# A change to a kernel

A Trainium2 kernel in raw Bass. Each change is traced through the code before it is run; then its result is given, and at the end why.

## The inputs

From the reference program:

~~~python
kernel_name = 'mk_flamingo_gated_d2_seqx_r4_a4b20e'
~~~

The reference program's inputs, by name, type and shape:

~~~text
x: float32 [16, 256, 256]
ctx_1024: float32 [16, 256, 256]
itok_BxSx2_0_63: int32 [16, 256, 2]
mask_Bx1xSxS2_ik1: int32 [16, 1, 256, 256]
g_xattn: float32 [2]
g_ffn: float32 [2]
L0_xattn_Wq: float32 [256, 256]
L0_xattn_bq: float32 [256]
L0_xattn_Wk: float32 [256, 256]
L0_xattn_bk: float32 [256]
L0_xattn_Wv: float32 [256, 256]
L0_xattn_bv: float32 [256]
L0_xattn_Wp: float32 [256, 256]
L0_xattn_bp: float32 [256]
L0_ffn_gate_w: float32 [8, 256]
L0_ffn_gate_bias: float32 [8]
L0_ffn_w1: float32 [8, 512, 256]
L0_ffn_w2: float32 [8, 256, 512]
L0_ffn_w3: float32 [8, 512, 256]
L0_ffn_sw1: float32 [512, 256]
L0_ffn_sw2: float32 [256, 512]
L0_ffn_sw3: float32 [512, 256]
L1_xattn_W_q: float32 [256, 1024]
L1_xattn_b_q: float32 [1024]
L1_xattn_W_k: float32 [256, 1024]
L1_xattn_b_k: float32 [1024]
L1_xattn_W_v: float32 [256, 1024]
L1_xattn_b_v: float32 [1024]
L1_xattn_W_o: float32 [1024, 256]
L1_xattn_b_o: float32 [256]
L1_ffn_clip_x: float32 [1]
L1_ffn_clip_down: float32 [1]
L1_ffn_w_gate: float32 [704, 256]
L1_ffn_w_up: float32 [704, 256]
L1_ffn_w_down: float32 [256, 704]
~~~

## The kernel

This version passes the check below. Parts that the changes do not touch are left out, as marked.

~~~python
import concourse.bass as bass
from concourse import mybir
from contextlib import ExitStack
import math
import numpy as np
F32 = mybir.dt.float32
F16 = mybir.dt.float16
BF16 = mybir.dt.bfloat16
I32 = mybir.dt.int32
U32 = mybir.dt.uint32
ACT = mybir.ActivationFunctionType
ALU = mybir.AluOpType
AX = mybir.AxisListType
B, S, D = 16, 256, 256
P = 128
TILES = B * S // P
KD = D // P
# ... lines 18 to 21 left out
    def __init__(self, sem, per, start=1):
        self.sem, self.per, self.start = sem, per, start
    def wait(self, eng, b, k):
        eng.wait_ge(self.sem, b * self.per + k + self.start)
class Chain:
    def __init__(self, sem, per):
        self.sem, self.per = sem, per
# ... lines 29 to 36 left out
class Scope:
    taken = []
    def __init__(self, nc, ctx, tag):
        self.nc, self.ctx, self.tag = nc, ctx, tag
    def sb(self, name, shape, dt=F32):
        return self.ctx.enter_context(self.nc.sbuf_tensor(f"{self.tag}_{name}", shape, dt))
    def ps(self, name, shape, dt=F32):
        return self.ctx.enter_context(self.nc.psum_tensor(f"{self.tag}_{name}", shape, dt))
    def sem(self, name):
        sem = self.nc.alloc_semaphore(f"{self.tag}_{name}")
        Scope.taken.append(sem)
        return sem
# ... lines 49 to 55 left out
def end_of_part(nc):
    nc.clear_and_free_semaphores(list(Scope.taken))
    Scope.taken.clear()
    nc.all_engine_barrier()
def three_products(nc, out, a_hi, a_lo, b_hi, b_lo, chunks):
    n = 0
    last = None
    for kt in range(chunks):
        for a, b in ((a_hi, b_hi), (a_hi, b_lo), (a_lo, b_hi)):
            last = nc.tensor.matmul(out, a(kt), b(kt), start=(n == 0), stop=(n == 3 * chunks - 1))
            n += 1
    return last
def setup_phase(nc, ctx, X, x_d, itok_d, g_x_d, g_f_d, consts):
    ident, ident16, identb, is0, not0, cosT, sinT, gates = consts
    s = Scope(nc, ctx, "su")
# ... lines 71 to 86 left out
    with nc.Block() as block:
# ... lines 88 to 113 left out
        def _(dve):
# ... lines 115 to 123 left out
            link(nc.vector.tensor_scalar(turns[:], turns[:], ROUND, None, ALU.subtract))
# ... lines 125 to 140 left out
            sv = sinT[:].rearrange("p t (c i j) -> p t c i j", c=2, i=2)
            for i in range(2):
                link(nc.vector.tensor_copy(cv[:, :, :, i, :], cs[:]))
                link(nc.vector.tensor_scalar(sv[:, :, :, i, :], sn[:], 2.0 * i - 1.0, None, ALU.mult))
        @block.scalar
        def _(act):
            act.wait_ge(g_in, 32)
            nc.scalar.activation(gates[:], graw[:], ACT.Tanh)
# ... lines 149 to 157 stand in the diff
    r = s.sb("r", [P, TILES])
    stats_done, steps, var_ready, root_ready = s.sem("stats_done"), s.sem("steps"), s.sem("var_ready"), s.sem("root_ready")
# ... lines 160 to 169 stand in the diff
                ch.link(dve, ins)
            link(nc.vector.tensor_tensor(dm[:], st[:, :, 1], st[:, :, 4], ALU.subtract))
            link(nc.vector.tensor_tensor(mean[:], st[:, :, 1], st[:, :, 4], ALU.add))
            link(nc.vector.tensor_scalar(mean[:], mean[:], 0.5, None, ALU.mult))
            link(nc.vector.tensor_tensor(dm[:], dm[:], dm[:], ALU.mult))
            link(nc.vector.tensor_tensor(v[:], st[:, :, 2], st[:, :, 5], ALU.add))
            link(nc.vector.tensor_scalar(v[:], v[:], 1.0 / D, EPS, ALU.mult, ALU.add))
            link(nc.vector.scalar_tensor_tensor(v[:], dm[:], 0.25, v[:], ALU.mult, ALU.add))
            dve.sem_inc(var_ready, 1)
            dve.wait_ge(root_ready, 1)
            link(nc.vector.reciprocal(r[:], t[:]))
            link(nc.vector.tensor_tensor(dm[:], r[:], r[:], ALU.mult))
            link(nc.vector.tensor_tensor(dm[:], dm[:], v[:], ALU.mult))
            link(nc.vector.tensor_scalar(dm[:], dm[:], -0.5, 1.5, ALU.mult, ALU.add))
            link(nc.vector.tensor_tensor(rstd[:], r[:], dm[:], ALU.mult))
        @block.scalar
        def _(act):
            act.wait_ge(var_ready, 1)
# ... lines 188 to 214 stand in the diff
    def turn(n):
        for plan in plans:
            for do in plan.get(n, []):
                do()
    return [lambda n=n: turn(n) for n in range(turns)]
def pipeline(eng, front, back):
    def run(steps_front, steps_back):
        for k in range(max(len(steps_front), len(steps_back))):
# ... lines 223 to 227 left out
    with eng.Fori(0, B // 2 - 1) as i:
# ... lines 229 to 233 left out
def attention0(nc, ctx, X, mean, rstd, ctxT_d, w_d, bias_d, consts):
    ident, ident16, identb, is0, not0, cosT, sinT, gates = consts
    s = Scope(nc, ctx, "a0")
    dh = D // H
    W = {n: (s.sb(f"w{n}h", [P, KD * D], F16), s.sb(f"w{n}l", [P, KD * D], F16)) for n in "qkvp"}
    bias = s.sb("bias", [P, 4, D])
    with ExitStack() as c2:
        load_split(nc, c2, "w0", [(w_d[n].rearrange("(k p) n -> p k n", p=P), W[n][0][:], W[n][1][:]) for n in "qkvp"], KD * D)
    Wv = {n: tuple(t[:].rearrange("p (k n) -> p k n", k=KD) for t in W[n]) for n in "qkvp"}
    GW = 64
# ... lines 244 to 247 left out
    xn = s.sb("xn", [P, 2, D])
# ... lines 249 to 252 left out
    Qst, Kst = s.sb("Qst", [P, 2, H, GW]), s.sb("Kst", [P, 2, H, GW])
    Qst16 = s.sb("Qst16", [P, 2, H, GW], F16)
# ... lines 255 to 273 left out
    xn_ready, x_hi, x_lo = s.counter("xn_ready", 1), s.counter("x_hi", 1), s.counter("x_lo", 1)
# ... lines 275 to 288 left out
    def front_order(steps, scores, last, ahead=[]):
# ... lines 290 to 294 left out
    with nc.Block() as block:
        @block.sync
        def _(sp):
            for i, n in enumerate("qkvp"):
                sp.dma_start(bias[:, i, :], bias_d[n].partition_broadcast(P)).then_inc(consts_in, 16)
            src = ctxT_d.rearrange("(k p) t -> p k t", p=P)
            with sp.Fori(0, B) as b:
                ctx_lo.wait(sp, b, 0)
                sp.dma_start(ctxin[:], src[:, :, bass.ts(b, S)]).then_inc(ctx_in.sem, 16)
        @block.gpsimd
        def _(pool):
# ... lines 306 to 312 left out
            with pool.Fori(0, B) as b:
                ctx_hi.wait(pool, b, 1)
                nc.gpsimd.tensor_tensor(cl[:], ctxin[:], ch[:], ALU.subtract).then_inc(ctx_lo.sem, 1)
        CLEARED = 14
        @block.tensor
        def _(pe):
# ... lines 319 to 325 left out
            def front(b, par):
# ... lines 327 to 332 left out
                def inputs():
                    xn_ready.wait(pe, b, 1)
# ... lines 335 to 422 left out
        def _(act):
            act.wait_ge(cleared, CLEARED)
            def context_high(b, first):
# ... lines 426 to 428 left out
                nc.scalar.activation(ch[:], ctxin[:], ACT.Copy).then_inc(ctx_hi.sem, 1)
            def ahead(b):
                return [lambda: context_high(b + 1, False)] if not isinstance(b, int) or b < B - 1 else []
            def front(b, par):
                def inputs():
                    f_full.wait(act, b, 1)
                    nc.scalar.activation(xh[:].rearrange("p k t -> p (k t)"), pF[0][:], ACT.Copy).then_inc(x_hi.sem, 1)
# ... lines 436 to 442 left out
                def q32_copies():
                    for q in range(4):
                        f_full.wait(act, b, 11 + q)
                        nc.scalar.activation(Q32[par][:, 2 * q:2 * q + 2, :].rearrange("p a t -> p (a t)"), pF[q % 2][:],
                                             ACT.Copy).then_inc(q32_ready.sem, 1)
                return front_order([inputs, none, k_copies], None, q32_copies, ahead(b))
            def back(b, par):
# ... lines 450 to 454 left out
                def finish():
                    g_full.wait(act, b, 3)
                    nc.scalar.activation(oh[:].rearrange("p k t -> p (k t)"), pG[:], ACT.Copy).then_inc(o_hi.sem, 1)
# ... lines 458 to 461 left out
        def _(dve):
# ... lines 463 to 466 left out
            def normalised(b, first):
# ... lines 468 to 473 left out
                last.then_inc(xn_ready.sem, 1)
            def ahead(b):
                return [lambda: normalised(b + 1, False)] if not isinstance(b, int) or b < B - 1 else []
            def front(b, par):
# ... lines 478 to 493 left out
                def inputs():
                    front_steps.begin(b)
                    x_hi.wait(dve, b, 1)
                    nc.vector.tensor_tensor(xl[:].rearrange("p k t -> p (k t)"), pF[0][:], xh[:].rearrange("p k t -> p (k t)"),
                                            ALU.subtract).then_inc(x_lo.sem, 1)
# ... lines 499 to 529 left out
                def q16_copies():
                    for q in range(2):
                        f_full.wait(dve, b, 9 + q)
                        src = pF[q % 2][:].bitcast(F16)
# ... lines 534 to 547 left out
            def back(b, par):
# ... lines 549 to 553 left out
                def normalise():
                    back_steps.begin(b)
                    for j in range(2):
                        g_full.wait(dve, b, j + 1)
                        sums = pG[:].rearrange("p (h r) -> p h r", r=32)
                        back_steps.link(dve, nc.vector.reciprocal(rec[:, j, :], sums[:, :, dh]))
                        nc.vector.tensor_tensor(heads(O[:, j, :]), sums[:, :, 0:dh], rec[:, j:j + 1, :].rearrange("p a h -> p h a").broadcast_to([P, H, dh]),
                                                ALU.mult).then_inc(o_ready.sem, 1)
                def low():
                    o_hi.wait(dve, b, 1)
                    nc.vector.tensor_tensor(ol[:].rearrange("p k t -> p (k t)"), pG[:], oh[:].rearrange("p k t -> p (k t)"),
                                            ALU.subtract).then_inc(o_lo.sem, 1)
# ... lines 566 to 577 left out
def attention1(nc, ctx, X, mean, rstd, ctxT_d, mask_d, maskT_d, w_d, bias_d, consts):
# ... lines 579 to 584 left out
    W = {n: (s.sb(f"w{n}h", [P, KD * INNER], F16), s.sb(f"w{n}l", [P, KD * INNER], F16)) for n in "qkvo"}
# ... lines 586 to 593 left out
    xn = s.sb("xn", [P, 2, D])
# ... lines 595 to 622 left out
    xn_ready, x_hi, x_lo = s.counter("xn_ready", 1), s.counter("x_hi", 1), s.counter("x_lo", 1)
# ... lines 624 to 636 left out
    def front_order(first, keys, values, queries, scores, last, more={}):
        def jobs(turns, job):
# ... lines 639 to 641 left out
    with nc.Block() as block:
        @block.sync
        def _(sp):
# ... lines 645 to 648 left out
            src = ctxT_d.rearrange("(k p) t -> p k t", p=P)
            mq = mask_d.rearrange("(t p) k -> p t k", p=P)
            mk = maskT_d.rearrange("(t p) q -> p t q", p=P)
            with sp.Fori(0, B) as b:
                ctx_lo.wait(sp, b, 0)
                sp.dma_start(ctxin[:], src[:, :, bass.ts(b, S)]).then_inc(ctx_in.sem, 16)
                masks.wait(sp, b, 0)
                sp.dma_start(maskin[:, 0, :, :], mq[:, bass.ds(2 * b, 2), :]).then_inc(mask_in.sem, 16)
                sp.dma_start(maskin[:, 1, :, :], mk[:, bass.ds(2 * b, 2), :]).then_inc(mask_in.sem, 16)
        @block.gpsimd
        def _(pool):
# ... lines 660 to 668 left out
            def context_low(b):
                ctx_hi.wait(pool, b, 1)
                nc.gpsimd.tensor_tensor(cl[:], ctxin[:], ch[:], ALU.subtract).then_inc(ctx_lo.sem, 1)
# ... lines 672 to 675 left out
            def back(b, par):
                def low(p2):
                    o_hi.wait(pool, b, p2 + 1)
                    nc.gpsimd.tensor_tensor(ol[:, p2, :], ON[:, p2 % 2, :], oh[:, p2, :], ALU.subtract).then_inc(o_lo.sem, 1)
# ... lines 680 to 684 left out
        def _(pe):
            pe.wait_ge(cleared, CLEARED)
            def front(b, par):
# ... lines 688 to 694 left out
                def inputs():
                    xn_ready.wait(pe, b, 1)
# ... lines 697 to 736 left out
            def back(b, par):
# ... lines 738 to 757 left out
                def project(p2):
                    o_lo.wait(pe, b, p2 + 1)
                    for j in range(2):
                        ts = slice(j * P, (j + 1) * P)
# ... lines 762 to 787 left out
        def _(act):
            act.wait_ge(cleared, CLEARED)
            act.wait_ge(consts_in, 64)
            def context_high(b, first):
# ... lines 792 to 794 left out
                nc.scalar.activation(ch[:], ctxin[:], ACT.Copy).then_inc(ctx_hi.sem, 1)
            def ahead(b):
                return [lambda: context_high(b + 1, False)] if not isinstance(b, int) or b < B - 1 else []
            def front(b, par):
                def inputs():
                    f_full.wait(act, b, 1)
                    nc.scalar.activation(xh[:].rearrange("p k t -> p (k t)"), pF[0][:], ACT.Copy).then_inc(x_hi.sem, 1)
# ... lines 802 to 818 left out
            def back(b, par):
# ... lines 820 to 824 left out
                def evacuate(p2):
                    pv_full.wait(act, b, p2 + 1)
                    on_ready.wait(act, b, max(p2 - 1, 0))
                    nc.scalar.activation(OS[p2 % 2][:], pO[:], ACT.Copy).then_inc(pv_out.sem, 1)
                def high(p2):
                    on_ready.wait(act, b, p2 + 1)
                    if p2 == 0:
                        g_full.wait(act, b, 0)
                    nc.scalar.activation(oh[:, p2, :], ON[:, p2 % 2, :], ACT.Copy).then_inc(o_hi.sem, 1)
                return spread(18, {ST[p2]: [lambda p2=p2: exps(p2)] for p2 in range(PAIRS)},
                              {PV[p2]: [lambda p2=p2: evacuate(p2)] for p2 in range(PAIRS)},
                              {PV[p2] + 2: [lambda p2=p2: high(p2)] for p2 in range(PAIRS)})
# ... lines 837 to 839 left out
        def _(dve):
            dve.wait_ge(cleared, CLEARED)
            dve.wait_ge(consts_in, 64)
            def normalised(b, first):
                if not first:
                    f_full.wait(dve, b, 1 - f_full.per)
                for j in range(2):
                    t = 2 * b + j
                    last = nc.vector.tensor_scalar(xn[:, j, :], X[:, bass.ds(t, 1), :].rearrange("p a d -> p (a d)"),
                                                   mean[:, bass.ds(t, 1)], rstd[:, bass.ds(t, 1)], ALU.subtract, ALU.mult)
                last.then_inc(xn_ready.sem, 1)
            def ahead(b):
                return [lambda: normalised(b + 1, False)] if not isinstance(b, int) or b < B - 1 else []
            def front(b, par):
                def inputs():
                    x_hi.wait(dve, b, 1)
                    nc.vector.tensor_tensor(xl[:].rearrange("p k t -> p (k t)"), pF[0][:], xh[:].rearrange("p k t -> p (k t)"),
                                            ALU.subtract).then_inc(x_lo.sem, 1)
# ... lines 858 to 861 left out
                def keys(q):
                    k_hi.wait(dve, b, q + 1)
                    for a in range(2):
                        p2 = 2 * q + a
                        for h in range(2):
                            r = slice(64 * h, 64 * h + 64)
                            last = nc.vector.scalar_tensor_tensor(KL[par][h][r, p2, :], pF[(1 + q) % 2][r, a * S:(a + 1) * S],
                                                                  bqk[r, 1, p2:p2 + 1], KH[par][h][r, p2, :], ALU.add, ALU.subtract)
# ... lines 870 to 875 left out
                def queries(q):
                    q_hi.wait(dve, b, q + 1)
                    for a in range(2):
                        p2 = 2 * q + a
                        last = nc.vector.scalar_tensor_tensor(QL[par][:, p2, :], pF[(9 + q) % 2][:, a * S:(a + 1) * S],
                                                              bqk[:, 0, p2:p2 + 1], QH[par][:, p2, :], ALU.add, ALU.subtract)
# ... lines 882 to 888 left out
                def negate():
# ... lines 890 to 893 left out
                    neg_steps.link(dve, nc.vector.tensor_tensor(nR[:], nM[:], NM[:, :, 0, :], ALU.subtract))
                    neg_steps.link(dve, nc.vector.tensor_copy(NM[:, :, 1, :], nR[:]))
                    nc.vector.tensor_tensor(NM[:, :, 2, :], nR[:], NM[:, :, 1, :], ALU.subtract).then_inc(neg_parts.sem, 1)
                    neg_steps.end()
                return front_order([inputs], keys, values, queries, maxima, [negate], {8: [make_masks, *ahead(b)]})
            def back(b, par):
# ... lines 900 to 912 left out
                def finish():
# ... lines 914 to 916 left out
                    xb = X[:, bass.ds(2 * b, 2), :].rearrange("p t d -> p (t d)")
# ... lines 918 to 924 left out
NE, TOPK, F0 = 8, 2, 512
FK = F0 // P
SLOT_TILES = TOPK * TILES + NE
def moe_router(nc, ctx, X, mean, rstd, XT, gwh, gwl, rows_d, L, consts):
    s = Scope(nc, ctx, "mr")
    xn = [s.sb(f"xn{i}", [P, D]) for i in range(2)]
    row = [s.sb(f"row{i}", [P, 2, D], F16) for i in range(2)]
    pX = [s.ps(f"pX{i}", [P, 2, KD, P], F16) for i in range(2)]
    pL = [s.ps(f"pL{i}", [P, NE]) for i in range(2)]
    xn_ready, hi_ready, lo_ready = s.counter("xn_ready", 1), s.counter("hi_ready", 1), s.counter("lo_ready", 1)
    xt_full, xt_ready, l_full, l_out = s.counter("xt_full", 1), s.counter("xt_ready", 1), s.counter("l_full", 1), s.counter("l_out", 1)
    stored = [s.counter(f"stored{i}", 16) for i in range(2)]
    rows = rows_d.rearrange("(t p) d -> t p d", p=P)
    with nc.Block() as block:
        @block.sync
        def _(sp):
            with sp.Fori(0, TILES // 2) as i:
                for q in range(2):
                    t = 2 * i + q
                    lo_ready.wait(sp, t, 1)
                    sp.dma_start(rows[bass.ds(t, 1), :, :].rearrange("a p d -> (a p) d"), row[q][:].rearrange("p a d -> p (a d)"))\
                        .then_inc(stored[q].sem, 16)
            for q in range(2):
# ... lines 948 to 989 stand in the diff
    TE = [P, TILES, NE]
    gb = s.sb("gb", [P, NE])
    mx, sm = s.sb("mx", [P, TILES]), s.sb("sm", [P, TILES])
    sc, bi, tmp, cand = s.sb("sc", TE), s.sb("bi", TE), s.sb("tmp", TE), s.sb("cand", TE)
    oh = [s.sb(f"oh{k}", TE) for k in range(TOPK)]
    w = s.sb("w", [P, TOPK, TILES])
    picked = s.sb("picked", TE, BF16)
    eidx_i, eidx = s.sb("eidx_i", TE, I32), s.sb("eidx", TE)
    before, ones = s.sb("before", [P, P], BF16), s.sb("ones", [P, P], BF16)
# ... lines 999 to 1005 left out
    posf = s.sb("posf", [P, TOPK, TILES])
# ... lines 1007 to 1011 left out
    NB = 4
# ... lines 1013 to 1022 left out
    with nc.Block() as block:
        @block.sync
        def _(sp):
            sp.dma_start(gb[:], gb_d.partition_broadcast(P)).then_inc(gb_in, 16)
# ... lines 1027 to 1031 left out
        def _(pool):
# ... lines 1033 to 1044 left out
            def scatter(i, first):
                for q in range(NB):
                    k, half = q % TOPK, q // TOPK
                    t = 2 * i + half
                    if not first:
                        scattered[q].wait(pool, i, 0)
                    nc.gpsimd.tensor_copy(idx[q][:], POS[:, k, bass.ds(t, 1)]).then_inc(copied, 1)
                    nc.gpsimd.tensor_copy(val[q][:], tok[:, bass.ds(t, 1)]).then_inc(copied, 1)
# ... lines 1053 to 1058 left out
            with pool.Fori(1, TILES * TOPK // NB) as i:
                scatter(i, False)
            for q in range(NB):
                scattered[q].wait(pool, TILES * TOPK // NB, 0)
# ... lines 1063 to 1076 left out
        def _(dve):
# ... lines 1078 to 1086 left out
            for dst, src in ((eidx, eidx_i), (steps, steps_i), (sid, sid_i), (tok, tok_i)):
                link(V.tensor_copy(dst[:], src[:]))
            link(V.reduce_max(mx[:], L[:], AX.X))
            V.tensor_tensor(tmp[:], L[:], over_e(mx[:]), ALU.subtract).then_inc(exp_in, 1)
# ... lines 1091 to 1095 left out
            for k in range(TOPK):
# ... lines 1097 to 1113 left out
            src, n = tot, 0
            for sh in (1, 2, 4, 8, 16):
# ... lines 1116 to 1118 left out
                src, n = dst, n + 1
# ... lines 1120 to 1136 left out
            V.tensor_copy(POS[:], posf[:]).then_inc(pos_ready, 1)
# ... lines 1138 to 1149 left out
    for st in range(n - 3, n):
        step(st, st % 4, lambda d: (st + d) // 4, False, st == n - 1)
def mlp_phase(nc, ctx, tag, n, X, XT, W1, W3, W2, consts, routed):
# ... lines 1153 to 1162 left out
    if routed:
        IDS, ETAB, rows_d, y_d = routed
# ... lines 1165 to 1168 left out
        pX = s.ps("pX", [P, 2, KD, P], F16)
        idx_ready = s.counter("idx_ready", 1)
        gathered = [s.counter(f"gathered{i}", 16, start=0) for i in range(4)]
        stored = [s.counter(f"stored{i}", 16) for i in range(4)]
        xt_full, xt_ready = s.counter("xt_full", 1), s.counter("xt_ready", 1)
    with nc.Block() as block:
        if routed:
            @block.gpsimd
            def _(pool):
                def gather(st, q):
                    nc.gpsimd.tensor_copy(idx[q][:], IDS[:, bass.ds(st, 1)]).then_inc(idx_ready.sem, 1)
# ... lines 1180 to 1186 left out
                with pool.Fori(1, n // 4) as i:
                    for q in range(4):
                        xt_full.wait(pool, i * 4, q - 3)
                        gather(i * 4 + q, q)
            @block.sync
            def _(sp):
                yv = y_d.rearrange("(s p) d -> s p d", p=P)
                with sp.Fori(0, n // 4) as i:
                    for q in range(4):
                        st = i * 4 + q
                        y_out.wait(sp, st, 1)
                        sp.dma_start(yv[bass.ds(st, 1), :, :].rearrange("a p d -> (a p) d"), yb[q][:]).then_inc(stored[q].sem, 16)
                for q in range(4):
                    stored[q].wait(sp, n // 4, 0)
        @block.tensor
        def _(pe):
            def xt_transposes(st, q, it):
                gathered[q].wait(pe, it, 16)
                xt_ready.wait(pe, st, 0)
                for part in range(2):
                    for kt in range(KD):
                        last = nc.tensor.transpose(pX[:, part, kt, :], xg[q][:, part, kt * P:(kt + 1) * P], ident16[:])
                last.then_inc(xt_full.sem, 1)
            def expert(st):
                if not routed:
                    return bass.ds(NE, 1)
                return bass.ds(pe.value_load(ETAB[0:1, bass.ds(st, 1)], min_val=0, max_val=NE - 1), 1)
            def down(st):
# ... lines 1215 to 1217 left out
                three_products(nc, pY[:], lambda k: hh[:, k, :], lambda k: hl[:, k, :],
                               lambda k: W2[0][:, e, k, :].rearrange("p a n -> p (a n)"),
                               lambda k: W2[1][:, e, k, :].rearrange("p a n -> p (a n)"), FK).then_inc(y_full.sem, 1)
            def step(st, q, turn, first, last_one):
                if routed:
                    if first:
# ... lines 1224 to 1226 left out
                    xt_ready.wait(pe, st, 1)
                    src = xt[q % 2]
                    ah, al = (lambda kt: src[:, 0, kt, :]), (lambda kt: src[:, 1, kt, :])
                else:
                    ah, al = (lambda kt: XT[:, 0, kt, bass.ts(st, P)]), (lambda kt: XT[:, 1, kt, bass.ts(st, P)])
                e = expert(st)
                for out, W, full, free in ((pG, W1, gate_full, silu_ready), (pU, W3, up_full, h_ready)):
                    free.wait(pe, st, 0)
                    three_products(nc, out[:], ah, al, lambda kt: W[0][:, e, kt, :].rearrange("p a n -> p (a n)"),
                                   lambda kt: W[1][:, e, kt, :].rearrange("p a n -> p (a n)"), KD).then_inc(full.sem, 1)
                if not first:
# ... lines 1238 to 1247 left out
        def _(act):
            def step(st, q, turn, first, last_one):
# ... lines 1250 to 1253 left out
                nc.scalar.activation(hh[:].rearrange("p k t -> p (k t)"), pH[:], ACT.Copy).then_inc(hh_ready.sem, 1)
            steps_of(act, n, step)
        @block.vector
        def _(dve):
            def xt_copy(st, q):
                xt_full.wait(dve, st, 1)
                nc.vector.tensor_copy(xt[q % 2][:], pX[:]).then_inc(xt_ready.sem, 1)
            def result(st, q, it):
                y_full.wait(dve, st, 1)
                if routed:
                    stored[q].wait(dve, it, 0)
                    nc.vector.tensor_copy(yb[q][:], pY[:]).then_inc(y_out.sem, 1)
                else:
                    x = X[:, bass.ds(st, 1), :].rearrange("p a d -> p (a d)")
                    nc.vector.scalar_tensor_tensor(x, pY[:], gates[:, 2:3], x, ALU.mult, ALU.add).then_inc(y_out.sem, 1)
            def step(st, q, turn, first, last_one):
                if routed:
                    if first:
# ... lines 1272 to 1277 left out
                ht_full.wait(dve, st, 0)
                nc.vector.tensor_tensor(h[:], SG[:], pU[:], ALU.mult).then_inc(h_ready.sem, 1)
                if not first:
                    result(st - 1, (q - 1) % 4, turn(-1))
                hh_ready.wait(dve, st, 1)
                nc.vector.tensor_tensor(hl[:].rearrange("p k t -> p (k t)"), pH[:], hh[:].rearrange("p k t -> p (k t)"),
                                        ALU.subtract).then_inc(hl_ready.sem, 1)
                if last_one:
# ... lines 1286 to 1292 stand in the diff
    y = [s.sb(f"y{i}", [P, D]) for i in range(NB)]
    idx_ready = s.sem("idx_ready")
    gathered = [s.counter(f"gathered{i}", 16, start=0) for i in range(NB)]
    added = s.counter("added", NB)
    with nc.Block() as block:
        @block.gpsimd
        def _(pool):
            with pool.Fori(0, TILES * TOPK // NB) as i:
                added.wait(pool, i, 0)
                for q in range(NB):
                    nc.gpsimd.tensor_copy(idx[q][:], POS[:, q % TOPK, bass.ds(i * (NB // TOPK) + q // TOPK, 1)]).then_inc(idx_ready, 1)
                pool.wait_ge(idx_ready, (i + 1) * NB)
                nc.gpsimd.nop(nofuse=True)
                for q in range(NB):
                    nc.gpsimd.indirect_dma_start(out=y[q][:], out_offset=None, in_=y_d,
                                                 in_offset=bass.IndirectOffsetOnAxis(ap=idx[q][:], axis=0)).then_inc(gathered[q].sem, 16)
        @block.vector
        def _(dve):
            with dve.Fori(0, TILES * TOPK // NB) as i:
                for q in range(NB):
                    t = i * (NB // TOPK) + q // TOPK
                    x = X[:, bass.ds(t, 1), :].rearrange("p a d -> p (a d)")
# ... lines 1315 to 1322 stand in the diff
         for n in ("w1", "w3", "w2")}
    gw = [s.sb(f"gw{part}", [P, KD, NE], F16) for part in "hl"]
    XT = s.sb("XT", [P, 2, KD, TILES * P], F16)
    L = s.sb("L", [P, TILES, NE])
    POS = s.sb("POS", [P, TOPK, TILES], U32)
    GW = s.sb("GW", [P, TOPK, TILES])
    ETAB = s.sb("ETAB", [1, SLOT_TILES], I32)
    IDS = s.sb("IDS", [P, SLOT_TILES], U32)
    flat = "p k n -> p (k n)"
    with ExitStack() as c2:
        load_split(nc, c2, "wg", [(gw_d.rearrange("(k p) n -> p k n", p=P), gw[0][:].rearrange(flat), gw[1][:].rearrange(flat))], KD * NE)
    with ExitStack() as c2:
        jobs = [(w_d[n][e].rearrange("(k p) n -> p k n", p=P), W[n][0][:, e, :, :].rearrange(flat), W[n][1][:, e, :, :].rearrange(flat))
                for n in ("w1", "w3", "w2") for e in range(NE + 1)]
        load_split(nc, c2, "we", jobs, KD * F0)
    with ExitStack() as c2:
        moe_router(nc, c2, X, mean, rstd, XT, gw[0], gw[1], rows_d, L, consts)
    with ExitStack() as c2:
        moe_route(nc, c2, L, gb_d, consts[7], consts, slots_d, POS, GW, ETAB, IDS)
    for tag, n, routed in (("ms", TILES, None), ("me", SLOT_TILES, (IDS, ETAB, rows_d, y_d))):
# ... lines 1343 to 1349 stand in the diff
BLK = 512
QMAX = 127.0
def quant_weights(nc, ctx, wg_d, wu_d, wd_d, WG, WU, WD, sg, su, WDS, consts):
    ident, identb = consts[0], consts[2]
    s = Scope(nc, ctx, "qw")
    nat = [s.sb(f"nat{i}", [P, IT, D]) for i in range(2)]
    natd = s.sb("natd", [P, KD, I1])
    q = [s.sb(f"q{i}", [P, IT, D], BF16) for i in range(2)]
# ... lines 1358 to 1365 left out
    loaded, padded, steps, ready, full, out = (s.sem(x) for x in ("loaded", "padded", "steps", "ready", "full", "out"))
    with nc.Block() as block:
        @block.sync
        def _(sp):
            for n, src in ((0, wg_d), (1, wu_d)):
                sp.dma_start(nat[n][:, 0:IT - 1, :], src[0:(IT - 1) * P, :].rearrange("(m p) d -> p m d", p=P)).then_inc(loaded, 16)
                sp.wait_ge(padded, n + 1)
                sp.dma_start(nat[n][0:LASTROWS, IT - 1, :], src[(IT - 1) * P:I1, :]).then_inc(loaded, 16)
            sp.dma_start(natd[:], wd_d.rearrange("(k p) i -> p k i", p=P)).then_inc(loaded, 16)
# ... lines 1375 to 1380 left out
        def _(dve):
# ... lines 1382 to 1384 left out
            dve.wait_ge(loaded, 80)
            for src, m, r, sc, dst, cols in ((nat[0], mx[0], rv[0], sg, q[0], IT), (nat[1], mx[1], rv[1], su, q[1], IT),
                                             (natd, mxd, rvd, mxd, qd, KD)):
                ch.link(dve, V.tensor_reduce(m[:], src[:], AX.X, ALU.max, apply_absolute_value=True))
                ch.link(dve, V.tensor_scalar(sc[:], m[:], 1.0 / QMAX, None, ALU.mult))
                ch.link(dve, V.reciprocal(r[:], sc[:]))
                for i in range(cols):
                    ch.link(dve, V.tensor_scalar(src[:, i, :], src[:, i, :], r[:, i:i + 1], QMAX, ALU.mult, ALU.min))
                ch.link(dve, V.tensor_scalar(src[:], src[:], -QMAX - 1.0, ROUND, ALU.max, ALU.add))
                V.tensor_scalar(dst[:], src[:], ROUND, None, ALU.subtract).then_inc(ready, 1)
# ... lines 1395 to 1422 left out
        def _(act):
            n = 0
            for W in (WG, WU):
                for m0 in (0, 4):
                    w = min(4, IT - m0)
                    act.wait_ge(full, n + 1)
                    nc.scalar.activation(W[:, :, m0 * P:(m0 + w) * P], pW[n % 2][:, :, 0:w * P], ACT.Copy).then_inc(out, 1)
                    n += 1
            for m0 in (0, 3):
                act.wait_ge(full, n + 1)
                for m in range(m0, m0 + 3):
                    rows = min(P, I1 - m * P)
                    last = nc.scalar.activation(WD[0:rows, m, :].rearrange("p (k n) -> p k n", k=KD),
                                                pW[n % 2][0:rows, :, (m - m0) * P:(m - m0 + 1) * P], ACT.Copy)
# ... lines 1437 to 1439 left out
            nc.scalar.activation(WDS[:], pD[:], ACT.Copy)
def ffn1(nc, ctx, X, mean, rstd, w_d, clip_d, out_d, consts):
    ident, ident16, identb, gates = consts[0], consts[1], consts[2], consts[7]
    s = Scope(nc, ctx, "f1")
# ... lines 1444 to 1447 left out
    with ExitStack() as c2:
        quant_weights(nc, c2, w_d["g"], w_d["u"], w_d["d"], WG, WU, WD, sg, su, WDS, consts)
# ... lines 1450 to 1456 left out
    def scale_steps(name, which, col):
        row, top = s.sb(f"{name}row", [1, P]), s.sb(f"{name}top", [1, 1])
        pR, pB = s.ps(f"{name}pR", [1, P]), s.ps(f"{name}pB", [P, 1])
        col_ready, row_full, top_ready, all_full, st = (s.sem(f"{name}{x}") for x in ("col", "rowf", "topr", "allf", "st"))
# ... lines 1461 to 1475 left out
    with ExitStack() as c2:
# ... lines 1477 to 1480 left out
        pX = [s2.ps(f"pX{i}", [P, KD, BLK], BF16) for i in range(2)]
        clip_in, xn_done, m_done, sig_in, sig_out, sig_done = (s2.sem(x) for x in ("clip_in", "xn_done", "m_done", "sig_in", "sig_out", "sig_done"))
        scale_done, ones_ready, rounded = s2.sem("scale_done"), s2.sem("ones_ready"), s2.counter("rounded", 2)
        q_ready, xt_full, xt_out = s2.counter("q_ready", 1), s2.counter("xt_full", 1), s2.counter("xt_out", 1)
        keep = s.ctx
        s.ctx = c2
        col_ready, scale_pe, scale_dve = scale_steps("a", 0, mcol[:])
        s.ctx = keep
        with nc.Block() as block:
# ... lines 1490 to 1497 left out
            def _(act):
                act.wait_ge(clip_in, 32)
                nc.scalar.activation(sig[:], clip[:], ACT.Exp, scale=-1.0).then_inc(sig_out, 1)
                with act.Fori(0, NBLK // 2) as i:
                    for q in range(2):
                        n = i * 2 + q
                        rounded.wait(act, n, 2)
                        xt_full.wait(act, i * 2, 0)
# ... lines 1506 to 1508 left out
                        xt_full.wait(act, n, 1)
                        nc.scalar.activation(XQT[:, :, bass.ts(n, BLK)], pX[q][:], ACT.Copy).then_inc(xt_out.sem, 1)
            @block.vector
            def _(dve):
                V = nc.vector
                with dve.Fori(0, TILES) as t:
                    V.tensor_scalar(XN[:, bass.ds(t, 1), :].rearrange("p a d -> p (a d)"), X[:, bass.ds(t, 1), :].rearrange("p a d -> p (a d)"),
                                    mean[:, bass.ds(t, 1)], rstd[:, bass.ds(t, 1)], ALU.subtract, ALU.mult).then_inc(xn_done, 1)
# ... lines 1517 to 1531 left out
            def _(pe):
                pe.wait_ge(ones_ready, 1)
                scale_pe(pe)
                with pe.Fori(0, NBLK // 2) as i:
                    for q in range(2):
# ... lines 1537 to 1542 left out
                        last.then_inc(xt_full.sem, 1)
    HT = s.sb("HT", [P, NBLK, IT, BLK])
    hmx, hcol = s.sb("hmx", [P, NBLK]), s.sb("hcol", [P, 1])
    with ExitStack() as c2:
# ... lines 1547 to 1554 left out
        with nc.Block() as block:
# ... lines 1556 to 1559 left out
            def _(pe):
                with pe.Fori(0, NBLK) as n:
                    for m in range(IT):
                        for bank, W, full, free in ((pG, WG, g_full, silu), (pU, WU, u_full, h_ready)):
                            free.wait(pe, n, max(m - 1, 0))
                            for k in range(KD):
                                last = nc.tensor.matmul(bank[m % 2][:], W[:, k, m * P:(m + 1) * P], XQT[:, k, bass.ts(n, BLK)],
# ... lines 1567 to 1569 left out
            def _(act):
                act.wait_ge(scales, 2)
                with act.Fori(0, NBLK) as n:
# ... lines 1573 to 1578 left out
            def _(dve):
# ... lines 1580 to 1584 left out
                with dve.Fori(0, NBLK) as n:
                    for m in range(IT):
# ... lines 1587 to 1589 left out
                        V.scalar_tensor_tensor(HT[0:rows, bass.ds(n, 1), m, :].rearrange("p a t -> p (a t)"), pU[m % 2][0:rows, :],
                                               sux[0:rows, m:m + 1], SG[m % 2][0:rows, :], ALU.mult, ALU.mult).then_inc(h_ready.sem, 1)
                    h_ready.wait(dve, n, IT)
                    V.tensor_reduce(hmx[:, bass.ds(n, 1)], HT[:, bass.ds(n, 1), :, :].rearrange("p a m t -> p (a m t)"), AX.X, ALU.max,
# ... lines 1594 to 1596 left out
    with ExitStack() as c2:
# ... lines 1598 to 1604 left out
        stored = s2.sem("stored")
        keep = s.ctx
        s.ctx = c2
        col_ready, scale_pe, scale_dve = scale_steps("b", 1, hcol[:])
        s.ctx = keep
        with nc.Block() as block:
            @block.vector
            def _(dve):
# ... lines 1613 to 1618 left out
                def round_block(n):
                    hv = HT[:, bass.ds(n, 1), :, :].rearrange("p a m t -> p (a m t)")
# ... lines 1621 to 1623 left out
                def results(n):
                    for half in range(2):
# ... lines 1626 to 1630 left out
                        x = X[:, bass.ds(n * 4 + 2 * half, 2), :].rearrange("p t d -> p (t d)")
                        V.tensor_tensor(x, x, y[:].rearrange("p t d -> p (t d)"), ALU.add).then_inc(y_out.sem, 1)
                round_block(0)
                with dve.Fori(0, NBLK - 1) as n:
# ... lines 1635 to 1638 left out
            def _(act):
                with act.Fori(0, NBLK // 2) as i:
                    for q in range(2):
# ... lines 1642 to 1644 left out
                        nc.scalar.activation(HQ[q][:].rearrange("p m t -> p (m t)"), HT[:, bass.ds(n, 1), :, :].rearrange("p a m t -> p (a m t)"),
                                             ACT.Copy, bias=-ROUND).then_inc(hq_ready.sem, 1)
            @block.tensor
            def _(pe):
                scale_pe(pe)
                with pe.Fori(0, NBLK // 2) as i:
# ... lines 1651 to 1663 left out
            def _(sp):
                ov = out_d.rearrange("(t p) d -> p t d", p=P)
                with sp.Fori(0, NBLK) as n:
                    y_out.wait(sp, n, 2)
                    sp.dma_start(ov[:, bass.ds(n * 4, 4), :], X[:, bass.ds(n * 4, 4), :]).then_inc(stored, 16)
                sp.wait_ge(stored, 16 * NBLK)
def network(nc, out_d, scratch, x_d, ctxT_d, itok_d, mask_d, maskT_d, g_x_d, g_f_d, w0, b0, wm, gate_w_d, gate_b_d, w1, b1, wf, clip_d):
    with ExitStack() as ctx:
        s = Scope(nc, ctx, "g")
# ... lines 1673 to 1698 stand in the diff
    import concourse.bacc as bacc
    from concourse.bass_utils import run_bass_kernel_spmd as run
    nc = bacc.Bacc("TRN2", target_bir_lowering=False, num_devices=1)
    arrays = {}
    def given(name, a):
        arrays[name] = np.ascontiguousarray(a)
        return nc.dram_tensor(name, arrays[name].shape, mybir.dt.from_np(arrays[name].dtype), kind="ExternalInput").ap()
    v = {name: np.asarray(a) for name, a in inputs.items()}
# ... lines 1707 to 1714 left out
    wm = {}
    for n in ("w1", "w3", "w2"):
        routed = given(f"m{n}", v[f"L0_ffn_{n}"].transpose(0, 2, 1))
        shared = given(f"ms{n}", v[f"L0_ffn_s{n}"].T)
        wm[n] = [routed[e, :, :] for e in range(NE)] + [shared]
# ... lines 1720 to 1724 left out
    scratch = (nc.dram_tensor("rows", [B * S, 2 * D], F16, kind="Internal").ap(),
               nc.dram_tensor("slots", [SLOT_TILES * P, 1], F32, kind="Internal").ap(),
               nc.dram_tensor("ys", [SLOT_TILES * P, D], F32, kind="Internal").ap())
    out = nc.dram_tensor("out", [B * S, D], F32, kind="ExternalOutput").ap()
    network(nc, out, scratch, x, ctxT, itok, mask, maskT, g_x, g_f, w0, b0, wm, gate_w, gate_b, w1, b1, wf, clip)
    r = run(nc, [arrays], core_ids=[0])
    return r.results[0]["out"].reshape(B, S, D)
~~~

## The check

Each version is built for the chip and then run in the instruction-level simulator with its race detector on. The run must end, and the outputs must be finite and agree with the reference within bounds. A version can fail by a data race, a semaphore race, a deadlock, NaN or inf, wrong values, a read of memory that it has not written, or a refusal by the build. The simulator fills memory that was never written with NaN and refuses most reads of bytes that still belong to an earlier tile. The race detector takes semaphore waits and drains, with what follows from them, as order. Queue order serves between TensorE's matmuls and transposes, except in the row-tile case below; on another engine it does not order a compute instruction's write after an earlier compute instruction's read, whatever the distance. It also counts as data races, when nothing orders them, two engines on one PSUM bank and 32-partition quadrant, reads included; two matmuls from different row tiles of one tiling mode into one bank and quadrant; and two Pool instructions in which different Q7 cores both read or both write the same 16 partitions, the cores being counted from each operand's start partition. A wait on an engine's compute instruction covers its earlier compute instructions. Most reads of SBUF or PSUM bytes last written under another tensor's name are refused, padding included.

## Change 1, to the kernel above

~~~diff
--- before.py
+++ after.py
@@ -149,9 +149,10 @@
             act.wait_ge(reduced, 1)
             nc.scalar.activation(sn[:], red[:], ACT.Sin).then_inc(sin_ready, 1)
             nc.scalar.activation(cs[:], mag[:], ACT.Sin).then_inc(sin_ready, 1)
-def layernorm_stats(nc, ctx, tag, X, mean, rstd):
+def tile_stats(nc, X, st, t):
+    return nc.vector.bn_stats(st[:, bass.ds(t, 1), :].rearrange("p a s -> p (a s)"), X[:, bass.ds(t, 1), :].rearrange("p a d -> p (a d)"))
+def layernorm_stats(nc, ctx, tag, X, st, mean, rstd, whole=False):
     s = Scope(nc, ctx, tag)
-    st = s.sb("st", [P, TILES, 6])
     dm = s.sb("dm", [P, TILES])
     v = s.sb("v", [P, TILES])
     t = s.sb("t", [P, TILES])
@@ -160,10 +161,12 @@
     with nc.Block() as block:
         @block.vector
         def _(dve):
-            with dve.Fori(0, TILES) as i:
-                nc.vector.bn_stats(st[:, bass.ds(i, 1), :].rearrange("p a s -> p (a s)"),
-                                   X[:, bass.ds(i, 1), :].rearrange("p a d -> p (a d)")).then_inc(stats_done, 1)
-            dve.wait_ge(stats_done, TILES)
+            if whole:
+                with dve.Fori(0, TILES // 4) as i:
+                    for u in range(4):
+                        last = tile_stats(nc, X, st, i * 4 + u)
+                    last.then_inc(stats_done, 1)
+                dve.wait_ge(stats_done, TILES // 4)
             ch = Chain(steps, 0)
             ch.begin(0)
             def link(ins):
@@ -188,27 +191,28 @@
             nc.scalar.activation(t[:], v[:], ACT.Sqrt).then_inc(root_ready, 1)
 def load_split(nc, ctx, tag, jobs, width):
     s = Scope(nc, ctx, tag)
-    stage = [s.sb(f"stage{i}", [P, width]) for i in range(2)]
-    loaded = [s.sem(f"loaded{i}") for i in range(2)]
+    NS = min(len(jobs), 4)
+    stage = [s.sb(f"stage{i}", [P, width]) for i in range(NS)]
+    loaded = [s.sem(f"loaded{i}") for i in range(NS)]
     hi_ready, lo_ready = s.sem("hi_ready"), s.sem("lo_ready")
     with nc.Block() as block:
         @block.sync
         def _(sp):
             for n, (src, hi, lo) in enumerate(jobs):
-                if n >= 2:
-                    sp.wait_ge(lo_ready, n - 1)
-                sp.dma_start(stage[n % 2][:, 0:width].rearrange("p (a b) -> p a b", a=src.shape[1]), src)\
-                    .then_inc(loaded[n % 2], 16)
+                if n >= NS:
+                    sp.wait_ge(lo_ready, n - NS + 1)
+                sp.dma_start(stage[n % NS][:, 0:width].rearrange("p (a b) -> p a b", a=src.shape[1]), src)\
+                    .then_inc(loaded[n % NS], 16)
         @block.scalar
         def _(act):
             for n, (src, hi, lo) in enumerate(jobs):
-                act.wait_ge(loaded[n % 2], 16 * (n // 2 + 1))
-                nc.scalar.activation(hi, stage[n % 2][:], ACT.Copy).then_inc(hi_ready, 1)
+                act.wait_ge(loaded[n % NS], 16 * (n // NS + 1))
+                nc.scalar.activation(hi, stage[n % NS][:], ACT.Copy).then_inc(hi_ready, 1)
         @block.vector
         def _(dve):
             for n, (src, hi, lo) in enumerate(jobs):
                 dve.wait_ge(hi_ready, n + 1)
-                nc.vector.tensor_tensor(lo, stage[n % 2][:], hi, ALU.subtract).then_inc(lo_ready, 1)
+                nc.vector.tensor_tensor(lo, stage[n % NS][:], hi, ALU.subtract).then_inc(lo_ready, 1)
 def none():
     pass
 def spread(turns, *plans):
@@ -948,42 +952,78 @@
                 stored[q].wait(sp, TILES // 2, 0)
         @block.vector
         def _(dve):
-            with dve.Fori(0, TILES // 2) as i:
-                for q in range(2):
-                    t = 2 * i + q
-                    lo_ready.wait(dve, t, 0)
-                    nc.vector.tensor_scalar(xn[q][:], X[:, bass.ds(t, 1), :].rearrange("p a d -> p (a d)"),
-                                            mean[:, bass.ds(t, 1)], rstd[:, bass.ds(t, 1)], ALU.subtract, ALU.mult)\
-                        .then_inc(xn_ready.sem, 1)
-                    hi_ready.wait(dve, t, 1)
-                    nc.vector.tensor_tensor(row[q][:, 1, :], xn[q][:], row[q][:, 0, :], ALU.subtract).then_inc(lo_ready.sem, 1)
-                    xt_full.wait(dve, t, 1)
-                    nc.vector.tensor_copy(XT[:, :, :, bass.ts(t, P)], pX[q][:]).then_inc(xt_ready.sem, 1)
+            def normalise(t, q, first=False):
+                if not first:
+                    lo_ready.wait(dve, t, -1)
+                nc.vector.tensor_scalar(xn[q][:], X[:, bass.ds(t, 1), :].rearrange("p a d -> p (a d)"),
+                                        mean[:, bass.ds(t, 1)], rstd[:, bass.ds(t, 1)], ALU.subtract, ALU.mult)\
+                    .then_inc(xn_ready.sem, 1)
+            def low(t, q):
+                hi_ready.wait(dve, t, 1)
+                nc.vector.tensor_tensor(row[q][:, 1, :], xn[q][:], row[q][:, 0, :], ALU.subtract).then_inc(lo_ready.sem, 1)
+            def keep(t, q):
+                xt_full.wait(dve, t, 1)
+                nc.vector.tensor_copy(XT[:, :, :, bass.ts(t, P)], pX[q][:]).then_inc(xt_ready.sem, 1)
+            normalise(0, 0, True)
+            normalise(1, 1, True)
+            low(0, 0)
+            with dve.Fori(0, TILES // 2 - 1) as i:
+                for u in (1, 2):
+                    t, q = i * 2 + u, u % 2
+                    normalise(t + 1, 1 - q)
+                    low(t, q)
+                    keep(t - 1, 1 - q)
+            low(TILES - 1, 1)
+            keep(TILES - 2, 0)
+            keep(TILES - 1, 1)
         @block.scalar
         def _(act):
-            with act.Fori(0, TILES // 2) as i:
+            def high(t, q, pair):
+                xn_ready.wait(act, t, 1)
+                if pair is not None:
+                    stored[q].wait(act, pair, 0)
+                    xt_full.wait(act, t, -1)
+                nc.scalar.activation(row[q][:, 0, :], xn[q][:], ACT.Copy).then_inc(hi_ready.sem, 1)
+            def logits(t, q):
+                l_full.wait(act, t, 1)
+                nc.scalar.activation(L[:, bass.ds(t, 1), :].rearrange("p a e -> p (a e)"), pL[q][:], ACT.Copy).then_inc(l_out.sem, 1)
+            high(0, 0, None)
+            high(1, 1, None)
+            with act.Fori(0, TILES // 2 - 1) as i:
                 for q in range(2):
-                    t = 2 * i + q
-                    xn_ready.wait(act, t, 1)
-                    stored[q].wait(act, i, 0)
-                    xt_full.wait(act, t, 0)
-                    nc.scalar.activation(row[q][:, 0, :], xn[q][:], ACT.Copy).then_inc(hi_ready.sem, 1)
-                    l_full.wait(act, t, 1)
-                    nc.scalar.activation(L[:, bass.ds(t, 1), :].rearrange("p a e -> p (a e)"), pL[q][:], ACT.Copy).then_inc(l_out.sem, 1)
+                    high(i * 2 + 2 + q, q, i + 1)
+                    logits(i * 2 + q, q)
+            logits(TILES - 2, 0)
+            logits(TILES - 1, 1)
         @block.tensor
         def _(pe):
-            with pe.Fori(0, TILES // 2) as i:
-                for q in range(2):
-                    t = 2 * i + q
-                    lo_ready.wait(pe, t, 1)
-                    for part in range(2):
-                        for kt in range(KD):
-                            last = nc.tensor.transpose(pX[q][:, part, kt, :], row[q][:, part, kt * P:(kt + 1) * P], consts[1][:])
-                    last.then_inc(xt_full.sem, 1)
-                    xt_ready.wait(pe, t, 1)
-                    l_out.wait(pe, t, 0)
-                    three_products(nc, pL[q][:], lambda kt: XT[:, 0, kt, bass.ts(t, P)], lambda kt: XT[:, 1, kt, bass.ts(t, P)],
-                                   lambda kt: gwh[:, kt, :], lambda kt: gwl[:, kt, :], KD).then_inc(l_full.sem, 1)
+            def transposes(t, q, first=False):
+                lo_ready.wait(pe, t, 1)
+                if not first:
+                    xt_ready.wait(pe, t, -1)
+                for part in range(2):
+                    for kt in range(KD):
+                        last = nc.tensor.transpose(pX[q][:, part, kt, :], row[q][:, part, kt * P:(kt + 1) * P], consts[1][:])
+                last.then_inc(xt_full.sem, 1)
+            def logits(t, q, first=False):
+                xt_ready.wait(pe, t, 1)
+                if not first:
+                    l_out.wait(pe, t, -1)
+                three_products(nc, pL[q][:], lambda kt: XT[:, 0, kt, bass.ts(t, P)], lambda kt: XT[:, 1, kt, bass.ts(t, P)],
+                               lambda kt: gwh[:, kt, :], lambda kt: gwl[:, kt, :], KD).then_inc(l_full.sem, 1)
+            transposes(0, 0, True)
+            transposes(1, 1, True)
+            logits(0, 0, True)
+            transposes(2, 0)
+            logits(1, 1, True)
+            with pe.Fori(0, TILES // 2 - 2) as i:
+                for u in (3, 4):
+                    t, q = i * 2 + u, u % 2
+                    transposes(t, q)
+                    logits(t - 1, 1 - q)
+            transposes(TILES - 1, 1)
+            logits(TILES - 2, 0)
+            logits(TILES - 1, 1)
 def moe_route(nc, ctx, L, gb_d, gates, consts, slots_d, POS, GW, ETAB, IDS):
     ident = consts[0]
     s = Scope(nc, ctx, "rt")
@@ -1286,7 +1326,7 @@
                     result(st, q, turn(0))
             steps_of(dve, n, step)
             y_out.wait(dve, n, 0)
-def moe_combine(nc, ctx, X, POS, GW, y_d):
+def moe_combine(nc, ctx, X, st, POS, GW, y_d):
     s = Scope(nc, ctx, "mc")
     NB = 8
     idx = [s.sb(f"idx{i}", [P, 1], U32) for i in range(NB)]
@@ -1315,8 +1355,11 @@
                     gathered[q].wait(dve, i, 16)
                     added.wait(dve, i, q)
                     nc.vector.scalar_tensor_tensor(x, y[q][:], GW[:, q % TOPK, bass.ds(t, 1)], x, ALU.mult, ALU.add).then_inc(added.sem, 1)
+                    if q % TOPK == TOPK - 1:
+                        added.wait(dve, i, q + 1)
+                        tile_stats(nc, X, st, t)
             added.wait(dve, TILES * TOPK // NB, 0)
-def moe(nc, ctx, X, mean, rstd, w_d, gw_d, gb_d, consts, scratch):
+def moe(nc, ctx, X, st, mean, rstd, w_d, gw_d, gb_d, consts, scratch):
     rows_d, slots_d, y_d = scratch
     s = Scope(nc, ctx, "mo")
     W = {n: tuple(s.sb(f"{n}{part}", [P, NE + 1, FK if n == "w2" else KD, D if n == "w2" else F0], F16) for part in "hl")
@@ -1343,7 +1386,7 @@
         with ExitStack() as c2:
             mlp_phase(nc, c2, tag, n, X, XT, W["w1"], W["w3"], W["w2"], consts, routed)
     with ExitStack() as c2:
-        moe_combine(nc, c2, X, POS, GW, y_d)
+        moe_combine(nc, c2, X, st, POS, GW, y_d)
 I1 = 704
 IT = -(-I1 // P)
 LASTROWS = I1 - (IT - 1) * P
@@ -1673,26 +1716,26 @@
         X = s.sb("X", [P, TILES, D])
         consts = (s.sb("ident", [P, P]), s.sb("ident16", [P, P], F16), s.sb("identb", [P, P], BF16), s.sb("is0", [P, 1]),
                   s.sb("not0", [P, 1]), s.sb("cosT", [P, TILES, H]), s.sb("sinT", [P, TILES, H]), s.sb("gates", [P, 4]))
-        mean, rstd = s.sb("mean", [P, TILES]), s.sb("rstd", [P, TILES])
+        st, mean, rstd = s.sb("st", [P, TILES, 6]), s.sb("mean", [P, TILES]), s.sb("rstd", [P, TILES])
         with ExitStack() as c2:
             setup_phase(nc, c2, X, x_d, itok_d, g_x_d, g_f_d, consts)
         with ExitStack() as c2:
-            layernorm_stats(nc, c2, "l0", X, mean, rstd)
+            layernorm_stats(nc, c2, "l0", X, st, mean, rstd, whole=True)
         with ExitStack() as c2:
             attention0(nc, c2, X, mean, rstd, ctxT_d, w0, b0, consts)
         end_of_part(nc)
         with ExitStack() as c2:
-            layernorm_stats(nc, c2, "l1", X, mean, rstd)
+            layernorm_stats(nc, c2, "l1", X, st, mean, rstd, whole=True)
         with ExitStack() as c2:
-            moe(nc, c2, X, mean, rstd, wm, gate_w_d, gate_b_d, consts, scratch)
+            moe(nc, c2, X, st, mean, rstd, wm, gate_w_d, gate_b_d, consts, scratch)
         end_of_part(nc)
         with ExitStack() as c2:
-            layernorm_stats(nc, c2, "l2", X, mean, rstd)
+            layernorm_stats(nc, c2, "l2", X, st, mean, rstd)
         with ExitStack() as c2:
             attention1(nc, c2, X, mean, rstd, ctxT_d, mask_d, maskT_d, w1, b1, consts)
         end_of_part(nc)
         with ExitStack() as c2:
-            layernorm_stats(nc, c2, "l3", X, mean, rstd)
+            layernorm_stats(nc, c2, "l3", X, st, mean, rstd, whole=True)
         with ExitStack() as c2:
             ffn1(nc, c2, X, mean, rstd, wf, clip_d, out_d, consts)
 def kernel(**inputs):
~~~

### Trace

1. Diff inventory.
 - `tile_stats` helper added. `layernorm_stats` takes `st` and `whole`; the loop is unrolled by 4 and `stats_done` is counted to 8.
 - `load_split`: `NS = min(len(jobs), 4)` stages and `loaded` semaphores.
 - `moe_router`: DVE, ACT and PE are software-pipelined over `xn`, `row`, `pX`, `pL`, `XT`, `L` and their counters. The SP store loop is unchanged.
 - `moe_combine`: `tile_stats` after each odd `q`, behind an added wait.
 - `network`: `st` is now one outer tensor; "l2" skips the whole pass.

2. Counter base. `wait` asks for `b * per + k + start`, and `added.wait(pool, i, 0)` at i=0 asks for 1 before anything has incremented. A default counter therefore begins at 1, set in left-out lines. So `wait(t, k)` means t+k increments have happened, and k=-1 means t-1 of them.

3. Unrolled statistics. TILES = 32, so 8 trips with tiles 0..3, 4..7, ..., 28..31. Only `last` increments, giving 8, and the wait is `TILES // 4` = 8. Is the third `bn_stats` of a trip covered? The check says a wait on an engine's compute instruction covers its earlier compute instructions, so all 32 rows of `st` are ordered before `st[:, :, 1]` is read.

4. "l2" without the pass: who writes `st`? In `moe_combine`, NB=8 and TOPK=2, so t = 4i + q//2. At q=1 of i=0, t=0; at q=7, t=3; at i=7, q=7, t=31. All 32 tiles are written, under the same tensor's name.
 - Does `tile_stats` read X before the second add lands? `added.wait(dve, i, q + 1)` at i=0, q=1 requires two adds, so the `scalar_tensor_tensor` just issued has finished. The Trainium skill's VectorE page says a DVE read-after-write needs such a semaphore, and it is there.
 - No later add touches that tile, so there is no write after this read inside the block.

5. The last `tile_stats` (t=31) comes after the last `added` increment, so the final `added.wait` (65) does not cover it. Does l2 read `st` too early? Between them stand the block's end and `end_of_part`, with `nc.all_engine_barrier()`. The code relies on block ends elsewhere: `nc.scalar.activation(WDS[:], pD[:], ACT.Copy)` closes its block without an increment, although WDS is an output handed on to `ffn1`. The reader in l2 is on the far side of a barrier, which orders it. X is not altered between the adds and l2, so the values are right.

6. `load_split`. For 27 expert jobs NS=4. Job 4 waits `lo_ready` ≥ 1, so low(0) is done, and low(0) followed high(0) through `hi_ready`; stage 0 has no reader left. Job 26 waits ≥ 23, meaning low(22), on stage 2. ACT waits `loaded[2]` ≥ 16·(6+1) = 112 for job 26; jobs 2, 6, ..., 26 are seven DMAs, so the count matches. Two DMAs never share a semaphore in flight, because job n+4 follows low(n). One job gives NS=1, and n >= NS never occurs; four jobs need no reuse.

7. Space. Expert stages are 1024 fp32 = 4 KiB each, so 16 KiB in place of 8. Beside them: weights 6·18 = 108 KiB, X 32, XT 32, and a few KiB of tables and constants. That is near 195 KiB, against about 208 usable. `st` costs 768 bytes more in other phases.

8. Router indices.
 - DVE: n0, n1, low0, then 15 trips. Trip 0: n2, low1, keep0, n3, low2, keep1. Trip 7: n16, low15, keep14, n17, low16, keep15. Trip 14: n30, low29, keep28, n31, low30, keep29. Tail: low31, keep30, keep31. Each tile appears once.
 - ACT: h0, h1; trip 0 is h2, g0, h3, g1; trip 14 is h30, g28, h31, g29; tail g30, g31.
 - PE: T0, T1, G0, T2, G1; 14 trips from T3, G2, T4, G3 to T29, G28, T30, G29; tail T31, G30, G31.
 Parities `u % 2` match t % 2 throughout.

9. Router buffers.
 - `xn[q]`: `lo_ready.wait(dve, t, -1)` gives low(t-2), which itself followed high(t-2). Both readers are finished.
 - `row[q]` high half: `stored[q].wait(act, pair, 0)` with pair=1 for t=2 requires store(0); `xt_full.wait(act, t, -1)` requires T0. T0 waited for low0, the remaining reader.
 - `row[q]` low half: low(t) waits high(t), so it inherits both.
 - `pX[q]`: T(t) waits `xt_ready` for t-1 keeps, thus keep(t-2).
 - `pL[q]`: G(t) waits `l_out` for t-1, thus the copy of t-2.
 - `XT`: G(t) waits keep(t), each slice being written once.
 The skipped waits on tiles 0 and 1 concern fresh buffers.

10. Does the new overlap deadlock? Following dependencies: n0, n1, h0, h1, low0, T0, n2, low1, keep0, T1, G0, h2 (n2, store0, T0), g0, n3, h3, low2, keep1, T2, G1, g1. In general low(t) needs h(t), which sits behind g(t-3); g(t-3) needs G(t-3), behind T(t-2), which needs low(t-2). That is earlier on DVE. At the tail, low31 needs h31 behind g28, G28 and T29, needing low29. No cycle appears.

11. PSUM bank overlap is new: DVE reads `pX[0]` while PE writes `pX[1]`, and ACT reads `pL[0]` while PE writes `pL[1]`. `pX` is 2·2·128·2 = 1 KiB and `pL` 32 bytes, under a 2 KiB bank. If two shared a bank, the Trainium skill's PSUM page makes that a collision even at disjoint columns. The printed lines do not show how `psum_tensor` places small tensors. The old router never overlapped these accesses, so it proves nothing about placement. With a bank per tensor, four banks serve and the accesses are disjoint. This remains an open risk, not a fault shown by the code.

12. Weighing. Every counter, index and reuse closes. The riskiest new access by program order is `tile_stats` on freshly added X, closed by `added.wait(dve, i, q + 1)`, with its last output closed by the barrier in `end_of_part`. The remaining doubt is bank placement of `pX` and `pL`, which would appear as a data race. The forecast is that the version passes.

Verdict before the run: it passes the check (chance of passing: 80 in 100).

### Result

The version failed with a semaphore race.

~~~text
SemaphoreRace: Activation (I-3311) waits for semaphore $113 mr_xn_ready >= 2, which can be met by SP (I-3190) (incremented it to 1), DVE (I-3233) (incremented it to 2) and also by DVE (I-3233) (incremented it to 2), DVE (I-3234) (incremented it to 3): on hardware the wait may pass after either.
~~~

## Trying a fix

The Activation wait for `mr_xn_ready` >= 2 is `xn_ready.wait(act, t, 1)` in `high(0, 0, None)`. It should count SP's starting increment (to 1) and DVE I-3233, likely `normalise(0, 0, True)` (to 2). With `if not first:` DVE waits for nothing, so I-3233 and I-3234, `normalise(1, 1, True)`, may supply the 2 while SP's increment is missing. The old `lo_ready.wait(dve, t, 0)` and low part kept the second normalisation behind ACT's wait. The same slip touches `hi_ready` with two early `high` calls, `lo_ready`, and `xt_full` with `transposes(0, 0, True)` and `transposes(1, 1, True)`. Each producer must see its own counter's start before its first increment. Waiting there needs no assumption about the left-out order of SP's increments, so all seven pipelined counters get it.

~~~diff
--- before.py
+++ after.py
@@ -965,4 +965,6 @@
                 xt_full.wait(dve, t, 1)
                 nc.vector.tensor_copy(XT[:, :, :, bass.ts(t, P)], pX[q][:]).then_inc(xt_ready.sem, 1)
+            for c in (xn_ready, lo_ready, xt_ready):
+                c.wait(dve, 0, 0)
             normalise(0, 0, True)
             normalise(1, 1, True)
@@ -988,4 +990,6 @@
                 l_full.wait(act, t, 1)
                 nc.scalar.activation(L[:, bass.ds(t, 1), :].rearrange("p a e -> p (a e)"), pL[q][:], ACT.Copy).then_inc(l_out.sem, 1)
+            for c in (hi_ready, l_out):
+                c.wait(act, 0, 0)
             high(0, 0, None)
             high(1, 1, None)
@@ -1012,4 +1016,6 @@
                 three_products(nc, pL[q][:], lambda kt: XT[:, 0, kt, bass.ts(t, P)], lambda kt: XT[:, 1, kt, bass.ts(t, P)],
                                lambda kt: gwh[:, kt, :], lambda kt: gwl[:, kt, :], KD).then_inc(l_full.sem, 1)
+            for c in (xt_full, l_full):
+                c.wait(pe, 0, 0)
             transposes(0, 0, True)
             transposes(1, 1, True)
~~~

Each added wait asks for 0 + 0 + 1, which only the start can supply, because the waiting engine makes every later increment of that counter. I-3234 then follows both increments that ACT's wait counts. No count or buffer changes, and no wait depends on a peer's work, so no deadlock is added. What remains is a fault that this one hid, above all `pX` or `pL` tensors sharing a PSUM bank. The old structure makes whole-bank placement likely but not certain. Chance of passing: 85 in 100.

The patched version passed the check.

The patched version passed; it was not run on a chip. The patch cures the reported race with real order and keeps the pipelining. No run tested the seven waits one by one. "Each producer must see its own counter's start" is too strong. The second increments of `xt_ready`, `l_full` and `l_out` come after `stored[q].wait(act, pair, 0)` for tile 2, and so after a store by SP. If SP makes the starts before its store loop, which the left-out lines would have to show, those three waits are spare.

The try was also wrong to name `lo_ready` among the counters with the slip. Before `low(1, 1)` DVE runs `normalise(2, 0)`, whose `lo_ready.wait(dve, t, -1)` asks for 2, that is the start and `low(0, 0)`. The second `low` therefore already followed both, and the added wait on `lo_ready` is spare too. Nor does the old structure make whole-bank placement likely: as step 11 says, the old router never overlapped these accesses.

## Why change 1 failed

The rule behind the race detector's report: an increment that a wait for at least a count did not count is safe if it is ordered after that wait, or after the increments that the wait counted. The second normalisation was ordered after neither.

Before the change it came after ACT's wait, through `hi_ready` and `lo_ready`, so the first case protected it. The new wait on the start supplies the second.

For the named wait a chip seems unharmed (not run): both combinations contain I-3233, which writes `xn[0]`. A late SP increment leaves the count low, so ACT passes later, never before its data.

The trace in hindsight. Step 9 closed the point with "The skipped waits on tiles 0 and 1 concern fresh buffers." It assumed that those waits guarded buffer reuse alone. Step 2 had already derived that a counter begins at 1, but then took that increment as done: "`wait(t, k)` means t+k increments have happened" counts the other engine's increments rightly only once the start is ordered. No step asked who makes the start, or what keeps DVE's second increment behind it or behind ACT's wait. Step 12's "Every counter, index and reuse closes." is therefore false for `xn_ready`.

The printed diff was enough to raise this. It removes `lo_ready.wait(dve, t, 0)`, which at t=0 asks for 1 before any `low` has run, and it puts two normalisations ahead of the first `low`. `attention1` makes DVE pass `dve.wait_ge(consts_in, 64)` before its first `normalised`; the router has no printed counterpart.

Step 11's bank doubt applies to the patched version too, with the same `pX` and `pL`, and it drew no report there. The ordering in steps 3 to 6, 8 and 10 stands.

To carry over. When pipelining drops the first-trip waits on counters that start at 1, check each increment by another engine that a wait does not count: it is safe if it still comes after that wait, or after the increments that the wait counts, the starting one included. A wait that looks trivial at t=0 may be that order.
